# Gate/up PSUM banks and their SBUF staging buffers chosen by running block parity across token tiles

A Trainium2 kernel in raw Bass, reviewed for correctness before it was run.

## The reference

~~~python
import numpy as np
import jax
import jax.numpy as jnp
def _softmax(x, axis=-1):
    return jax.nn.softmax(x, axis=axis)
def _gelu(x):
    return jax.nn.gelu(x, approximate=True)
def _silu(x):
    return jax.nn.silu(x)
def _sigmoid(x):
    return jax.nn.sigmoid(x)
def _layernorm(x, axis=-1, eps=1e-05):
    m = jnp.mean(x, axis=axis, keepdims=True)
    v = jnp.var(x, axis=axis, keepdims=True)
    return (x - m) / jnp.sqrt(v + eps)
def _scatter_add(tgt, idx, src, axis=0):
    return tgt.at[idx].add(src)
def _segment_sum(src, seg, n):
    return jax.ops.segment_sum(src, seg, n)
kernel_name = 'mk_cond_resid_d2_seqx_r8_f7ff6c'
def setup_inputs(seed: int=0):
    np.random.seed(seed)
    _w = jnp.asarray
    def _rec_inputs():
        import jax
        import jax.numpy as jnp
        _rk = jax.random.key(seed)
        x = -0.0003929 + 0.9999 * jax.random.normal(jax.random.fold_in(_rk, 1), (128, 32, 512), jnp.float32)
        _lenS = 32 - jax.random.randint(jax.random.fold_in(_rk, 7), (128,), 0, max(1, 32 // 4) + 1, jnp.int32)
        _lenS2 = 32 - jax.random.randint(jax.random.fold_in(_rk, 8), (128,), 0, max(1, 32 // 4) + 1, jnp.int32)
        itok_B_78_3631 = jax.random.randint(jax.random.fold_in(_rk, 11), (128,), 78, 454, jnp.int32)
        itok_B_2_6 = jax.random.randint(jax.random.fold_in(_rk, 12), (128,), 2, 7, jnp.int32)
        return (x, itok_B_78_3631, itok_B_2_6)
    x, itok_B_78_3631, itok_B_2_6 = _rec_inputs()
    def _L0_cond_setup():
        import math
        import jax, jax.numpy as jnp
        import numpy as np
        B, H, N, L = (16, 32, 64, 512)
        DT_MIN, DT_MAX = (0.001, 0.1)
        def _get_kernel(log_dt, C, log_A_real, A_imag, length):
            dt = jnp.exp(log_dt)
            Cc = C[..., 0] + 1j * C[..., 1]
            A = -jnp.exp(log_A_real) + 1j * A_imag
            dtA = A * dt[:, None]
            Ct = Cc * (jnp.exp(dtA) - 1.0) / A
            P = dtA[:, :, None] * jnp.arange(length, dtype=jnp.float32)
            K = 2.0 * jnp.einsum('hn,hnl->hl', Ct, jnp.exp(P)).real
            return K
        key = jax.random.key(seed)
        ks = jax.random.split(key, 5)
        u = jax.random.normal(ks[0], (B, H, L), dtype=jnp.float32)
        log_dt = jax.random.uniform(ks[1], (H,), dtype=jnp.float32) * (math.log(DT_MAX) - math.log(DT_MIN)) + math.log(DT_MIN)
        C = jax.random.normal(ks[2], (H, N, 2), dtype=jnp.float32)
        log_A_real = jnp.log(0.5 * jnp.ones((H, N), dtype=jnp.float32))
        A_imag = math.pi * jnp.broadcast_to(jnp.arange(N, dtype=jnp.float32), (H, N))
        D = jax.random.normal(ks[3], (H,), dtype=jnp.float32)
        length = jax.random.randint(ks[4], (B,), 1, L + 1, dtype=jnp.int32)
        return {'u': u, 'log_dt': log_dt, 'C': C, 'log_A_real': log_A_real, 'A_imag': A_imag, 'D': D, 'length': length}
    _L0_cond_all = _L0_cond_setup()
    _L0_cond_in = {k: v for k, v in _L0_cond_all.items() if k in ('log_dt', 'C', 'log_A_real', 'A_imag', 'D')}
    del _L0_cond_all
    def _L1_cond_setup():
        import jax, jax.numpy as jnp
        import numpy as np
        B, N, H, F = (4, 64, 512, 1376)
        L, R, RANK = (1, 16, 16)
        SCALE = 0.5
        key = jax.random.key(seed)
        ks = jax.random.split(key, 12)
        nrm = lambda k, shape, fan: jax.random.normal(k, shape, jnp.float32) * fan ** (-0.5)
        inp = {'x': jax.random.normal(ks[0], (B, N, H), jnp.float32), 'W_gate': nrm(ks[1], (F, H), H), 'W_up': nrm(ks[2], (F, H), H), 'W_down': nrm(ks[3], (H, F), F), 'A_gate': nrm(ks[4], (L, R, RANK, H), H), 'B_gate': nrm(ks[5], (L, R, F, RANK), RANK), 'A_up': nrm(ks[6], (L, R, RANK, H), H), 'B_up': nrm(ks[7], (L, R, F, RANK), RANK), 'A_down': nrm(ks[8], (L, R, RANK, F), F), 'B_down': nrm(ks[9], (L, R, H, RANK), RANK), 'lora_indices': jax.random.randint(ks[10], (B,), 0, R), 'layer_idx': 0}
        return inp
    _L1_cond_all = _L1_cond_setup()
    _L1_cond_in = {k: v for k, v in _L1_cond_all.items() if k in ('W_gate', 'W_up', 'W_down', 'A_gate', 'B_gate', 'A_up', 'B_up', 'A_down', 'B_down')}
    del _L1_cond_all
    return {'x': x, 'itok_B_78_3631': itok_B_78_3631, 'itok_B_2_6': itok_B_2_6, 'L0_cond_log_dt': _L0_cond_in['log_dt'], 'L0_cond_C': _L0_cond_in['C'], 'L0_cond_log_A_real': _L0_cond_in['log_A_real'], 'L0_cond_A_imag': _L0_cond_in['A_imag'], 'L0_cond_D': _L0_cond_in['D'], 'L1_cond_W_gate': _L1_cond_in['W_gate'], 'L1_cond_W_up': _L1_cond_in['W_up'], 'L1_cond_W_down': _L1_cond_in['W_down'], 'L1_cond_A_gate': _L1_cond_in['A_gate'], 'L1_cond_B_gate': _L1_cond_in['B_gate'], 'L1_cond_A_up': _L1_cond_in['A_up'], 'L1_cond_B_up': _L1_cond_in['B_up'], 'L1_cond_A_down': _L1_cond_in['A_down'], 'L1_cond_B_down': _L1_cond_in['B_down']}
def reference(x, itok_B_78_3631, itok_B_2_6, L0_cond_log_dt, L0_cond_C, L0_cond_log_A_real, L0_cond_A_imag, L0_cond_D, L1_cond_W_gate, L1_cond_W_up, L1_cond_W_down, L1_cond_A_gate, L1_cond_B_gate, L1_cond_A_up, L1_cond_B_up, L1_cond_A_down, L1_cond_B_down):
    import jax
    import jax.numpy as jnp
    def _L0_cond_ref(u, log_dt, C, log_A_real, A_imag, D, length):
        import math
        import jax, jax.numpy as jnp
        import numpy as np
        B, H, N, L = (16, 32, 64, 512)
        DT_MIN, DT_MAX = (0.001, 0.1)
        def _get_kernel(log_dt, C, log_A_real, A_imag, length):
            dt = jnp.exp(log_dt)
            Cc = C[..., 0] + 1j * C[..., 1]
            A = -jnp.exp(log_A_real) + 1j * A_imag
            dtA = A * dt[:, None]
            Ct = Cc * (jnp.exp(dtA) - 1.0) / A
            P = dtA[:, :, None] * jnp.arange(length, dtype=jnp.float32)
            K = 2.0 * jnp.einsum('hn,hnl->hl', Ct, jnp.exp(P)).real
            return K
        Bq, Hq, Lq = u.shape
        K = _get_kernel(log_dt, C, log_A_real, A_imag, Lq)
        n = 2 * Lq
        kf = jnp.fft.rfft(K, n=n)
        uf = jnp.fft.rfft(u, n=n)
        y = jnp.fft.irfft(uf * kf[None], n=n)[..., :Lq]
        y = y + u * D[:, None]
        mask = (jnp.arange(Lq)[None, :] < length[:, None]).astype(u.dtype)
        return y * mask[:, None, :]
    def _L1_cond_ref(x, W_gate, W_up, W_down, A_gate, B_gate, A_up, B_up, A_down, B_down, lora_indices, layer_idx):
        import jax, jax.numpy as jnp
        import numpy as np
        B, N, H, F = (4, 64, 512, 1376)
        L, R, RANK = (1, 16, 16)
        SCALE = 0.5
        def lora_add(base, inp, A, B):
            Ab = A[layer_idx][lora_indices]
            Bb = B[layer_idx][lora_indices]
            t = jnp.einsum('bri,bni->bnr', Ab, inp)
            return base + jnp.einsum('bor,bnr->bno', Bb, t) * SCALE
        gate = lora_add(jnp.einsum('bnh,fh->bnf', x, W_gate), x, A_gate, B_gate)
        up = lora_add(jnp.einsum('bnh,fh->bnf', x, W_up), x, A_up, B_up)
        act = jax.nn.silu(gate) * up
        down = lora_add(jnp.einsum('bnf,hf->bnh', act, W_down), act, A_down, B_down)
        return down
    x = x + _L0_cond_ref(x, L0_cond_log_dt, L0_cond_C, L0_cond_log_A_real, L0_cond_A_imag, L0_cond_D, itok_B_78_3631)
    x = x + _L1_cond_ref(x, L1_cond_W_gate, L1_cond_W_up, L1_cond_W_down, L1_cond_A_gate, L1_cond_B_gate, L1_cond_A_up, L1_cond_B_up, L1_cond_A_down, L1_cond_B_down, itok_B_2_6, 0)
    return x
_drawn_inputs = setup_inputs
def setup_inputs(seed=0):
    import zlib
    import numpy as np
    out = dict(_drawn_inputs(seed))
    spreads = {'L0_cond_log_A_real': (-0.6931471824645996, 0.2)}
    factors = {}
    for name, (base, spread) in spreads.items():
        noise = np.random.default_rng([zlib.crc32(name.encode()), seed]).standard_normal(out[name].shape)
        drawn = base * np.exp(spread * noise) if base else spread * noise
        out[name] = jnp.asarray(drawn.astype(out[name].dtype))
    for name, factor in factors.items():
        out[name] = (out[name] * factor).astype(out[name].dtype)
    return out
~~~

## The kernel before

This version failed with a data race:

~~~text
PsumBankConflict: PSUM bank conflict (core 0): Activation READ(ps) and the earlier PE WRITE(ps) both use PSUM bank 0, partitions 0-31, and nothing orders them: the earlier instruction is PE instruction #890 and engine Activation is only synchronized with PE instructions through #870. Two engines may not access one 2048-byte PSUM bank within the same 32-partition quadrant at the same time, reads included and whether or not their bytes overlap (here partitions 0-127 on PE and 0-95 on Activation): the bank is one single-ported RAM per partition and the hardware does not arbitrate. On trn2 the NEFF runs to completion and NRT reports TRAINIUM_NC_ERROR_TYPE_PSUM_COLLISION (NRT_EXEC_COMPLETED_WITH_ERR, code 1004), a colliding read can return corrupted data and a colliding Activation or DVE write is mostly dropped; measured for every pairing of a PE write, an Activation read or write and a DVE read or write in one block, clean across quadrants and across banks. Order the two with a semaphore wait, or put them on different banks. (neuron-cc's scheduler fences such pairs, in a pass concourse does not run; Tile serializes the accesses to each PSUM bank.)
Prior Instruction I-2105 :  PE Matmult out=[dt.float32@ps_set:[[4096, 128], [1, 256]]] in=[dt.float16@xstage_set+3584:[[4096, 128], [1, 256]], dt.float16@w_hi_set+2752:[[16640, 128], [1, 128]]] start_tensor_calc=False stop_tensor_calc=False tile_size=(128, 128) tile_position=(0, 0) 
[cut]
~~~

~~~python
from contextlib import ExitStack
import concourse.bass as bass
from concourse import mybir
F32 = mybir.dt.float32
F16 = mybir.dt.float16
I32 = mybir.dt.int32
ALU = mybir.AluOpType
ACT = mybir.ActivationFunctionType
P = 128
NB, NH, NL = 128, 32, 512
NST = 64
FF = 1376
R = 16
NAD = 16
KL = NL // P
FT = (FF + P - 1) // P
FLAST = FF - (FT - 1) * P
FH0 = 6 * P
FH1 = FF - FH0
FHS = [FH0, FH1]
CA, CC = 16, 32
KROW = NL + P
NW = 2 * KL * FF + FT * NL
WD0 = 2 * KL * FF
WCH = NW // NH
TB = 8
NT = NB // TB
TOK = TB * NH
Q = TOK // P
assert NW % NH == 0
S_X, S_W, S_T, S_ACT, S_T2 = 8.0, 256.0, 4.0, 4.0, 2.0
G_SCALE = S_X * S_W
O_SCALE = S_ACT * S_W
assert S_T * S_W == 0.5 * G_SCALE and S_T2 * S_W == 0.5 * O_SCALE
TWO_PI = 6.283185307179586
PI_HI, PI_MID = 6.28125, 0.0019350051879882812
PI_LO = TWO_PI - PI_HI - PI_MID
LN2 = 0.6931471805599453
LN2_HI = 0.693145751953125
LN2_LO = LN2 - LN2_HI
MAGIC = 12582912.0
EXP_C = [1 / 5040, 1 / 720, 1 / 120, 1 / 24, 1 / 6, 0.5, 1.0, 1.0]
NLA = 2 * KL * R * NAD // 2
LPARTS = [("A", h, NLA) for h in range(2)]
LPARTS += [("B", (blk, gu), FF) for blk in range(2) for gu in range(2)]
LPARTS += [("Ad", g, 4 * FT * R) for g in range(4)]
LPARTS += [("Bd", blk, NL) for blk in range(2)]
NLO = sum(n for _, _, n in LPARTS)
def build(nc, xt, wall, lora, ldt, lar, aim, cst, dvec, length, adapter, out):
    ctx = ExitStack()
    with ctx:
        def sb(name, shape, dt):
            return ctx.enter_context(nc.sbuf_tensor(name, shape, dt))
        def sem(name):
            return ctx.enter_context(nc.semaphore(name))
        krev = nc.dram_tensor("krev", [NH, KROW], F32, kind="Internal").ap()
        a_scr = nc.dram_tensor("a_scr", [NAD, P, 2, 2 * KL * R], F16, kind="Internal").ap()
        b_scr = nc.dram_tensor("b_scr", [NAD, 3, R, 2, FF], F16, kind="Internal").ap()
        ad_scr = nc.dram_tensor("ad_scr", [NAD, P, 2, FT * R], F16, kind="Internal").ap()
        bd_scr = nc.dram_tensor("bd_scr", [NAD, 2, R, 2, NL], F16, kind="Internal").ap()
        w_hi = sb("w_hi", [P, NW], F16)
        w_lo = sb("w_lo", [P, NW], F16)
        x1 = sb("x1", [P, KL, NH, NB], F32)
        up_lora = sb("up_lora", [P, 4 * 2 * FF], F16)
        lora_in = [up_lora[:, 4 * FF * i:4 * FF * i + 2 * FF].bitcast(F32) for i in range(2)]
        lora_hi = [up_lora[:, 4 * FF * i + 2 * FF:4 * FF * i + 3 * FF] for i in range(2)]
        lora_lo = [up_lora[:, 4 * FF * i + 3 * FF:4 * FF * i + 4 * FF] for i in range(2)]
        b_half = [up_lora[:, 0:8 * FH0].rearrange("p (j g f) -> p j g f", j=4, g=2),
                  up_lora[:, 8 * FH0:8 * FF].rearrange("p (j g f) -> p j g f", j=4, g=2)]
        a_buf = sb("a_buf", [P, TB, 2, KL, 2 * R], F16)
        ad_buf = sb("ad_buf", [P, TB, 2, FT, R], F16)
        bd_buf = sb("bd_buf", [P, Q, 2, NL], F16)
        xstage = sb("xstage", [P, 2, 2, KL, TB, NH], F16)
        wring = sb("wring", [P, 4, WCH], F32)
        act_hl = sb("act_hl", [P, FT, 2, TOK], F16)
        s_ring = act_hl[:, :, :, :].rearrange("p m e t -> p (m e t)")[:, 0:4 * 2 * NL].bitcast(F32)\
            .rearrange("p (s n) -> p s n", s=4)
        toep = xstage[:, 0].rearrange("p e k b h -> p (e k b h)").bitcast(F32).rearrange("p (s n) -> p s n", s=2)
        t_mov = sb("t_mov", [P, 2, 2, Q, P], F16)
        sg = sb("sg", [P, 2, TOK], F32)
        af = sb("af", [P, 2, TOK], F32)
        out_sb = sb("out_sb", [P, Q, NL], F32)
        mask = sg[:].rearrange("p a n -> p (a n)").rearrange("p (k b) -> p k b", k=KL)
        ym = out_sb
        sel = sb("sel", [P, Q * 2, R], F32)
        val = sb("val", [P, Q * 2, 3, R], F16)
        tt = sb("tt", [P, Q * 2, 2, 3 * R], F16)
        t2 = sb("t2", [P, Q, P], F16)
        t2a = sb("t2a", [P, Q, P], F16)
        ident = sb("ident", [P, P], F16)
        ident_x = sb("ident_x", [P, P], F16)
        pair_sel = sb("pair_sel", [P, 2], F32)
        half_pi = sb("half_pi", [P, 1], F32)
        wf = [w_hi[:, :].bitcast(F32), w_lo[:, :].bitcast(F32)]
        NE = CA + CC + 1
        NX = NH * NE
        def tmp(i, n0, shape):
            n = 1
            for s in shape:
                n *= s
            v = wf[i][:, n0:n0 + n]
            if len(shape) == 2:
                v = v.rearrange("p (a b) -> p a b", a=shape[0])
            return v
        theta = tmp(0, 0, [NH, NE])
        turns = tmp(0, NX, [NH, NE])
        sin_t = tmp(0, 2 * NX, [NH, NE])
        cos_t = tmp(0, 3 * NX, [NH, NE])
        mag_t = tmp(0, 4 * NX, [NH, NE])
        tab1 = tmp(1, 0, [NH, NE])
        tab2 = tmp(1, NX, [NH, NE])
        g1 = tmp(1, 2 * NX, [NH, CA])
        g2 = tmp(1, 2 * NX + NH * CA, [NH, CA])
        drow = tmp(1, 2 * NX + 2 * NH * CA, [NH, CC])
        ksb = tmp(1, 2 * NX + 2 * NH * CA + NH * CC, [NH, CC])
        at1 = 2 * NX + 2 * NH * CA + 2 * NH * CC
        lags = wf[1][:, at1:at1 + NE]
        ioti = wf[1][:, at1 + 64:at1 + 64 + KL * NB]
        leni = wf[1][:, at1 + 64 + KL * NB:at1 + 64 + KL * NB + NB].bitcast(I32)
        lenf = wf[1][:, at1 + 64 + KL * NB + NB:at1 + 64 + KL * NB + 2 * NB]
        at1 += 64 + KL * NB + 2 * NB
        zrow = wf[1][0:NH, at1:at1 + P]
        onehot = wf[1][0:1, at1 + P:at1 + P + CA]
        dval = wf[1][0:1, at1 + P + CA:at1 + P + CA + NH]
        small0 = at1 + P + CA + NH
        s0 = [0]
        def col(n=NH):
            s0[0] += n
            assert small0 + s0[0] <= NW // 2
            return wf[1][:, small0 + s0[0] - n:small0 + s0[0]]
        ex_in, ex_k, ex_r, ex_p, ex_o = [col(2 * NH) for _ in range(5)]
        a_im, c_re, c_im, a_re, d_re, d_im, e_re, e_im, w_re, w_im, den, ct_re, ct_im, u1, u2, coef_p, coef_q = \
            [col() for _ in range(17)]
        ps = ctx.enter_context(nc.psum_tensor("ps", [P, 8, 512], F32))
        s_par = sem("s_par")
        s_x = sem("s_x")
        s_pool = sem("s_pool")
        s_v = sem("s_v")
        s_a = sem("s_a")
        s_k = sem("s_k")
        s_kd = sem("s_kd")
        HB = 4
        s_s = [sem(f"s_s{i}") for i in range(HB)]
        s_r = sem("s_r")
        s_w = [sem(f"s_w{i}") for i in range(HB)]
        s_y = sem("s_y")
        s_ym = sem("s_ym")
        s_x1 = sem("s_x1")
        s_wh = sem("s_wh")
        s_wl = sem("s_wl")
        s_li = [sem(f"s_li{i}") for i in range(2)]
        s_lc = sem("s_lc")
        s_lo = [sem(f"s_lo{i}") for i in range(2)]
        s_ga = sem("s_ga")
        s_gb = [sem(f"s_gb{i}") for i in range(2)]
        s_gad = sem("s_gad")
        s_gbd = sem("s_gbd")
        s_xh = sem("s_xh")
        s_xl = sem("s_xl")
        s_ta = sem("s_ta")
        s_tt = sem("s_tt")
        s_tp = sem("s_tp")
        s_tm = sem("s_tm")
        s_sel = sem("s_sel")
        s_val = sem("s_val")
        s_t2h = sem("s_t2h")
        s_gu = sem("s_gu")
        s_sg = sem("s_sg")
        s_af = sem("s_af")
        s_ah = sem("s_ah")
        s_al = sem("s_al")
        s_d = sem("s_d")
        s_t2 = sem("s_t2")
        s_t2p = sem("s_t2p")
        s_t2a = sem("s_t2a")
        s_acc = sem("s_acc")
        s_ev0 = sem("s_ev0")
        s_ev1 = sem("s_ev1")
        s_out = sem("s_out")
        def wait(eng, s, v):
            if not isinstance(v, int) or v > 0:
                eng.wait_ge(s, v)
        block = ctx.enter_context(nc.Block())
        NPAR = 11
        N_STORE = {"A": 2, "B": 3, "Ad": 2, "Bd": 4}
        STORES = []
        for i, (kind, _, _) in enumerate(LPARTS):
            STORES.append((STORES[i - 2] if i >= 2 else 0) + N_STORE[kind])
        V_STEP = {}
        V_KSB = [0]
        def vector_part_a(dve, v):
            n = [0]
            def step(ins, name=None):
                n[0] += 1
                ins.then_inc(s_v, 1)
                dve.wait_ge(s_v, n[0])
                if name:
                    V_STEP[name] = n[0]
            def exp_poly(x, k, r, p, o):
                step(v.tensor_scalar(k, x, 1 / LN2, -125.0, ALU.mult, ALU.max))
                step(v.tensor_scalar(k, k, 126.0, MAGIC, ALU.min, ALU.add))
                step(v.tensor_scalar(k, k, MAGIC, None, ALU.subtract))
                step(v.scalar_tensor_tensor(r, k, -LN2_HI, x, ALU.mult, ALU.add))
                step(v.scalar_tensor_tensor(r, k, -LN2_LO, r, ALU.mult, ALU.add))
                step(v.tensor_scalar(p, r, EXP_C[0], None, ALU.mult))
                for c in EXP_C[1:-1]:
                    step(v.scalar_tensor_tensor(p, p, c, r, ALU.add, ALU.mult))
                step(v.tensor_scalar(o.bitcast(I32), k, 127.0, 8388608.0, ALU.add, ALU.mult))
                step(v.scalar_tensor_tensor(o, p, 1.0, o, ALU.add, ALU.mult))
            def bc(x, m):
                return x.unsqueeze(2).to_broadcast([x.shape[0], NH, m])
            dve.wait_ge(s_par, 16 * NPAR)
            dve.wait_ge(s_pool, 12)
            step(v.tensor_copy(lenf, leni))
            step(v.tensor_tensor(mask, lenf.unsqueeze(1).to_broadcast([P, KL, NB]),
                                 ioti.rearrange("p (k b) -> p k b", k=KL), ALU.is_gt))
            step(v.memset(drow[0:1], 0.0))
            step(v.tensor_copy(drow[0:1, :, CC - 1], dval))
            step(v.memset(tt[:], 0.0))
            step(v.memset(pair_sel[:], 0.0))
            for b in range(4):
                step(v.memset(pair_sel[32 * b:32 * b + 32, b % 2:b % 2 + 1], 1.0))
            step(v.memset(t2[:], 0.0))
            exp_poly(ex_in, ex_k, ex_r, ex_p, ex_o)
            dt = ex_o[:, 0:NH]
            step(v.tensor_tensor(d_im, a_im, dt, ALU.mult))
            lagb = lags.unsqueeze(1).to_broadcast([P, NH, NE])
            step(v.tensor_tensor(theta, bc(d_im, NE), lagb, ALU.mult))
            step(v.tensor_scalar(turns, theta, 1 / TWO_PI, MAGIC, ALU.mult, ALU.add))
            step(v.tensor_scalar(turns, turns, MAGIC, None, ALU.subtract))
            for c in (PI_HI, PI_MID, PI_LO):
                step(v.scalar_tensor_tensor(theta, turns, -c, theta, ALU.mult, ALU.add))
            step(v.tensor_scalar(theta, theta, 3.1415925, -3.1415925, ALU.min, ALU.max), "theta")
            step(v.scalar_tensor_tensor(turns, theta, -1.0, theta, ALU.mult, ALU.max), "abs_theta")
            step(v.tensor_scalar(a_re, ex_o[:, NH:2 * NH], -1.0, None, ALU.mult))
            step(v.tensor_tensor(d_re, a_re, dt, ALU.mult))
            step(v.tensor_tensor(mag_t, bc(d_re, NE), lagb, ALU.mult), "mag")
            exp_poly(d_re, ex_k[:, 0:NH], ex_r[:, 0:NH], ex_p[:, 0:NH], ex_o[:, 0:NH])
            dve.wait_ge(s_a, 3)
            last = NE - 1
            step(v.tensor_tensor(e_re, ex_o[:, 0:NH], cos_t[:, :, last], ALU.mult))
            step(v.tensor_tensor(e_im, ex_o[:, 0:NH], sin_t[:, :, last], ALU.mult))
            step(v.tensor_scalar(e_re, e_re, 1.0, None, ALU.subtract))
            step(v.tensor_tensor(u1, a_re, a_re, ALU.mult))
            step(v.tensor_tensor(u2, a_im, a_im, ALU.mult))
            step(v.tensor_tensor(u1, u1, u2, ALU.add))
            step(v.reciprocal(den, u1))
            step(v.tensor_tensor(u1, e_re, a_re, ALU.mult))
            step(v.tensor_tensor(u2, e_im, a_im, ALU.mult))
            step(v.tensor_tensor(u1, u1, u2, ALU.add))
            step(v.tensor_tensor(w_re, u1, den, ALU.mult))
            step(v.tensor_tensor(u1, e_im, a_re, ALU.mult))
            step(v.tensor_tensor(u2, e_re, a_im, ALU.mult))
            step(v.tensor_tensor(u1, u1, u2, ALU.subtract))
            step(v.tensor_tensor(w_im, u1, den, ALU.mult))
            step(v.tensor_tensor(u1, c_re, w_re, ALU.mult))
            step(v.tensor_tensor(u2, c_im, w_im, ALU.mult))
            step(v.tensor_tensor(ct_re, u1, u2, ALU.subtract))
            step(v.tensor_tensor(u1, c_re, w_im, ALU.mult))
            step(v.tensor_tensor(u2, c_im, w_re, ALU.mult))
            step(v.tensor_tensor(ct_im, u1, u2, ALU.add))
            top, low = slice(0, NST), slice(NST, 2 * NST)
            step(v.tensor_scalar(coef_p[top], ct_re[top], 2.0, None, ALU.mult))
            step(v.tensor_scalar(coef_p[low], ct_im[low], -2.0, None, ALU.mult))
            step(v.tensor_scalar(coef_q[top], ct_im[top], -2.0, None, ALU.mult))
            step(v.tensor_scalar(coef_q[low], ct_re[low], -2.0, None, ALU.mult))
            step(v.tensor_tensor(tab1, mag_t, sin_t, ALU.mult))
            step(v.tensor_tensor(tab2, mag_t, cos_t, ALU.mult))
            step(v.tensor_tensor(g1, bc(coef_p, CA), tab2[:, :, 0:CA], ALU.mult))
            step(v.tensor_tensor(g2, bc(coef_q, CA), tab1[:, :, 0:CA], ALU.mult))
            step(v.tensor_tensor(g1, g1, g2, ALU.add))
            step(v.tensor_copy(tab1[top, :, CA:CA + CC], tab2[top, :, CA:CA + CC]), "factors")
            dve.wait_ge(s_k, 1)
            step(v.tensor_copy(ksb[0:CA].rearrange("p h c -> p (h c)"),
                               ps[0:CA, 4:6, :].rearrange("p a n -> p (a n)")))
            V_KSB[0] = n[0]
        @block.vector
        def _(dve):
            v = nc.vector
            vector_part_a(dve, v)
            def head(h, j):
                dve.wait_ge(s_y, h + 1)
                v.tensor_tensor(ym[:, j % 2, :], ps[:, j % 2, :], mask.rearrange("p k b -> p (k b)"),
                                ALU.mult).then_inc(s_ym, 1)
                dve.wait_ge(s_wh, h + 1)
                v.scalar_tensor_tensor(w_lo[:, bass.ds(h * WCH, WCH)], wring[:, j, :], S_W,
                                       w_hi[:, bass.ds(h * WCH, WCH)], ALU.mult, ALU.subtract).then_inc(s_wl, 1)
                xs = x1[:, :, bass.ds(h, 1), :].rearrange("p k a b -> p k (a b)")
                dve.wait_ge(s_ym, h + 1)
                v.tensor_tensor(xs, xs, ym[:, j % 2, :].rearrange("p (k b) -> p k b", k=KL),
                                ALU.add).then_inc(s_x1, 1)
            dve.wait_ge(s_x, 16 * (NH // HB))
            with dve.Fori(0, NH // HB) as g:
                for j in range(HB):
                    head(g * HB + j, j)
            dve.wait_ge(s_x1, NH)
            def stage_lo(t, par):
                dve.wait_ge(s_xh, t + 1)
                for k in range(KL):
                    v.scalar_tensor_tensor(xstage[:, par, 1, k].rearrange("p b h -> p h b"),
                                           x1[:, k, :, bass.ds(t * TB, TB)], S_X,
                                           xstage[:, par, 0, k].rearrange("p b h -> p h b"),
                                           ALU.mult, ALU.subtract).then_inc(s_xl, 1)
            def lora_pairs(t):
                dve.wait_ge(s_ta, t + 1)
                for b in range(4):
                    rows = slice(32 * b, 32 * b + 32)
                    v.tensor_scalar(sel[rows].rearrange("p (q g) r -> p q (g r)", q=Q),
                                    ps[rows, 7, 0:Q * P].rearrange("p (q n) -> p q n", q=Q)
                                    [:, :, 2 * R * b:2 * R * b + 2 * R],
                                    S_T / G_SCALE, None, ALU.mult).then_inc(s_sel, 1)
                dve.wait_ge(s_sel, (t + 1) * 4)
                v.tensor_copy(val[:, :, 0, :], sel[:]).then_inc(s_val, 1)
                v.tensor_copy(val[:, :, 2, :], sel[:]).then_inc(s_val, 1)
                dve.wait_ge(s_val, t * 3 + 2)
                v.scalar_tensor_tensor(val[:, :, 1, :], sel[:], 1.0, val[:, :, 0, :], ALU.mult,
                                       ALU.subtract).then_inc(s_val, 1)
                dve.wait_ge(s_val, t * 3 + 3)
                wait(dve, s_tp, t)
                for j in range(2):
                    v.tensor_scalar(tt[:, :, j, :], val[:].rearrange("p n e r -> p n (e r)"),
                                    pair_sel[:, j:j + 1], None, ALU.mult).then_inc(s_tt, 1)
            def lora_down(t):
                dve.wait_ge(s_d, (t + 1) * FT)
                wait(dve, s_t2p, t)
                for b in range(4):
                    rows = slice(32 * b, 32 * b + 32)
                    v.tensor_scalar(t2[rows, :, 2 * R * b:2 * R * b + R], ps[rows, 4:6, R * b:R * b + R],
                                    S_T2 / O_SCALE, None, ALU.mult).then_inc(s_t2h, 1)
                dve.wait_ge(s_t2h, (t + 1) * 4)
                for b in range(4):
                    rows = slice(32 * b, 32 * b + 32)
                    v.scalar_tensor_tensor(t2[rows, :, 2 * R * b + R:2 * R * (b + 1)],
                                           ps[rows, 4:6, R * b:R * b + R], S_T2 / O_SCALE,
                                           t2[rows, :, 2 * R * b:2 * R * b + R],
                                           ALU.mult, ALU.subtract).then_inc(s_t2, 1)
            def down_turned(t):
                dve.wait_ge(s_t2p, t + 1)
                wait(dve, s_acc, t)
                v.tensor_copy(t2a[:], ps[:, 6, 0:P].bitcast(F16).rearrange("p (q n) -> p q n", q=Q))\
                    .then_inc(s_t2a, 1)
            def evacuate(t):
                dve.wait_ge(s_acc, t + 1)
                wait(dve, s_out, t * 16)
                v.tensor_scalar(out_sb[:, 1, :], ps[:, 3, :], 1 / O_SCALE, None, ALU.mult).then_inc(s_ev1, 1)
            def block_act(t, m):
                n = t * FT + m
                rows = slice(0, min(P, FF - m * P))
                dve.wait_ge(s_sg, n + 1)
                v.scalar_tensor_tensor(af[rows, m % 2], ps[rows, m % 2, TOK:2 * TOK], S_ACT / G_SCALE,
                                       sg[rows, m % 2], ALU.mult, ALU.mult).then_inc(s_af, 1)
                dve.wait_ge(s_ah, n + 1)
                v.tensor_tensor(act_hl[rows, m, 1], af[rows, m % 2], act_hl[rows, m, 0],
                                ALU.subtract).then_inc(s_al, 1)
            def tile(t, par, first, last):
                for m in range(FT):
                    block_act(t, m)
                    if m == 0 and not first:
                        lora_down(t - 1)
                    if m == 1 and not first:
                        down_turned(t - 1)
                    if m == 2 and not first:
                        evacuate(t - 1)
                    if m == 3 and not last:
                        stage_lo(t + 1, 1 - par)
                    if m == 6 and not last:
                        lora_pairs(t + 1)
            stage_lo(0, 0)
            lora_pairs(0)
            tile(0, 0, True, False)
            with dve.Fori(0, (NT - 2) // 2) as g:
                tile(g * 2 + 1, 1, False, False)
                tile(g * 2 + 2, 0, False, False)
            tile(NT - 1, 1, False, True)
            lora_down(NT - 1)
            down_turned(NT - 1)
            evacuate(NT - 1)
        @block.scalar
        def _(act):
            s = nc.scalar
            act.wait_ge(s_v, V_STEP["theta"])
            s.activation(sin_t, theta, ACT.Sin).then_inc(s_a, 1)
            act.wait_ge(s_v, V_STEP["abs_theta"])
            s.activation(cos_t, turns, ACT.Sin, bias=half_pi[:, 0:1], scale=-1.0).then_inc(s_a, 1)
            act.wait_ge(s_v, V_STEP["mag"])
            s.activation(mag_t, mag_t, ACT.Exp).then_inc(s_a, 1)
            def head(g, j, first):
                h = g * HB + j
                act.wait_ge(s_s[j], 16 * (g + 1))
                if not first:
                    act.wait_ge(s_y, h - 1)
                s.activation(toep[:, j % 2, :], s_ring[:, j, ::-1], ACT.Copy).then_inc(s_r, 1)
                act.wait_ge(s_w[j], 16 * (g + 1))
                s.activation(w_hi[:, bass.ds(h * WCH, WCH)], wring[:, j, :], ACT.Copy, scale=S_W).then_inc(s_wh, 1)
            act.wait_ge(s_k, 1)
            act.wait_ge(s_kd, 32)
            for j in range(HB):
                head(0, j, j < 2)
            with act.Fori(1, NH // HB) as g:
                for j in range(HB):
                    head(g, j, False)
            def stage_hi(t, par):
                if par == 0 and isinstance(t, int):
                    act.wait_ge(s_x1, NH)
                    act.wait_ge(s_wl, NH)
                else:
                    wait(act, s_acc, t - 1)
                s.activation(xstage[:, par, 0].rearrange("p k b h -> p k h b"),
                             x1[:, :, :, bass.ds(t * TB, TB)], ACT.Copy, scale=S_X).then_inc(s_xh, 1)
            def pairs_turned(t, par):
                act.wait_ge(s_tp, t + 1)
                wait(act, s_gu, (t - 1) * FT)
                s.activation(t_mov[0:3 * 2 * R, par].rearrange("p g q n -> p (g q n)"),
                             ps[0:3 * 2 * R, 6, 0:2 * P].bitcast(F16), ACT.Copy).then_inc(s_tm, 1)
            def evacuate(t):
                act.wait_ge(s_acc, t + 1)
                wait(act, s_out, t * 16)
                s.activation(out_sb[:, 0, :], ps[:, 2, :], ACT.Copy, scale=1 / O_SCALE).then_inc(s_ev0, 1)
            def block_act(t, m):
                n = t * FT + m
                rows = slice(0, min(P, FF - m * P))
                act.wait_ge(s_gu, n + 1)
                wait(act, s_af, n - 1)
                s.activation(sg[rows, m % 2], ps[rows, m % 2, 0:TOK], ACT.Silu, scale=1 / G_SCALE).then_inc(s_sg, 1)
                act.wait_ge(s_af, n + 1)
                wait(act, s_d, n + 1 - FT)
                s.activation(act_hl[rows, m, 0], af[rows, m % 2], ACT.Copy).then_inc(s_ah, 1)
            def tile(t, par, first, last):
                for m in range(FT):
                    block_act(t, m)
                    if m == 2 and not first:
                        evacuate(t - 1)
                    if m == 3 and not last:
                        stage_hi(t + 1, 1 - par)
                    if m == 8 and not last:
                        pairs_turned(t + 1, 1 - par)
            stage_hi(0, 0)
            pairs_turned(0, 0)
            tile(0, 0, True, False)
            with act.Fori(0, (NT - 2) // 2) as g:
                tile(g * 2 + 1, 1, False, False)
                tile(g * 2 + 2, 0, False, False)
            tile(NT - 1, 1, False, True)
            evacuate(NT - 1)
        @block.tensor
        def _(pe):
            mm = nc.tensor.matmul
            pe.wait_ge(s_v, V_STEP["factors"])
            for i in range(2):
                mm(ps[0:CA, 4 + i, :], onehot, drow[0:1].rearrange("p h c -> p (h c)")[:, 512 * i:512 * i + 512],
                   start=True, stop=False, skip_group_check=True)
            for h in range(NH):
                c0 = CC * (h % 16)
                last = mm(ps[0:CA, 4 + h // 16, c0:c0 + CC], g1[:, h, :], tab1[:, h, CA:CA + CC],
                          start=False, stop=True, skip_group_check=True)
            last.then_inc(s_k, 1)
            def head(h, j, first):
                pe.wait_ge(s_r, h + 1)
                if not first:
                    pe.wait_ge(s_ym, h - 1)
                for lk in range(KL):
                    for mk in range(lk + 1):
                        last = mm(ps[:, j % 2, lk * P:(lk + 1) * P], toep[:, j % 2, (lk - mk) * P:(lk - mk + 1) * P],
                                  x1[:, mk, bass.ds(h, 1), :].rearrange("p a b -> p (a b)"),
                                  start=(mk == 0), stop=(mk == lk))
                last.then_inc(s_y, 1)
            pe.wait_ge(s_x, 16 * (NH // HB))
            for j in range(HB):
                head(j, j, j < 2)
            with pe.Fori(1, NH // HB) as g:
                for j in range(HB):
                    head(g * HB + j, j, False)
            def lora_a(t, par):
                pe.wait_ge(s_xl, (t + 1) * KL)
                pe.wait_ge(s_ga, 16 * TB * (t + 1))
                wait(pe, s_tt, t * 2)
                if isinstance(t, int) and t == 0:
                    pe.wait_ge(s_wl, NH)
                for q in range(Q):
                    for k in range(KL):
                        for xe, ae in ((0, 0), (0, 1), (1, 0)):
                            last = mm(ps[:, 7, q * P:(q + 1) * P],
                                      xstage[:, par, xe, k, 4 * q:4 * q + 4, :].rearrange("p b h -> p (b h)"),
                                      a_buf[:, 4 * q:4 * q + 4, ae, k, :],
                                      start=(k == 0 and xe == 0 and ae == 0), stop=(k == KL - 1 and xe == 1))
                last.then_inc(s_ta, 1)
            def turn_pairs(t):
                pe.wait_ge(s_tt, (t + 1) * 2)
                wait(pe, s_t2a, t - 1)
                for g in range(2):
                    for q in range(Q):
                        last = nc.tensor.transpose(ps[0:3 * 2 * R, 6, (g * Q + q) * 64:(g * Q + q) * 64 + 64].bitcast(F16),
                                                   tt[:, q * 2 + g].rearrange("p j n -> p (j n)"), ident[:])
                last.then_inc(s_tp, 1)
            def gate_up(t, par, m):
                n = t * FT + m
                f = min(P, FF - m * P)
                wait(pe, s_af, n - 1)
                if m == 0:
                    pe.wait_ge(s_tm, t + 1)
                if m * P == 0:
                    pe.wait_ge(s_gb[0], 16 * TB * (t + 1))
                if m * P == FH0:
                    pe.wait_ge(s_gb[1], 16 * TB * (t + 1))
                half = 1 if m * P >= FH0 else 0
                fo = m * P - half * FH0
                for g in range(2):
                    o = ps[0:f, m % 2, g * TOK:(g + 1) * TOK]
                    for k in range(KL):
                        c0 = (g * KL + k) * FF + m * P
                        for we, xe in ((0, 0), (0, 1), (1, 0)):
                            w = (w_hi, w_lo)[we]
                            mm(o, w[:, c0:c0 + f], xstage[:, par, xe, k].rearrange("p b h -> p (b h)"),
                               start=(k == 0 and we == 0 and xe == 0), stop=False)
                    for j in range(4):
                        last = mm(ps[0:f, m % 2, g * TOK + 64 * j:g * TOK + 64 * j + 64],
                                  b_half[half][0:3 * 2 * R, j, g, fo:fo + f],
                                  t_mov[0:3 * 2 * R, par, g, j // 2, 64 * (j % 2):64 * (j % 2) + 64],
                                  start=False, stop=(j == 3))
                last.then_inc(s_gu, 1)
            def down(t, m):
                kf = min(P, FF - m * P)
                pe.wait_ge(s_al, t * FT + m + 1)
                if m == 0:
                    pe.wait_ge(s_gad, 16 * TB * (t + 1))
                    wait(pe, s_ev0, t)
                    wait(pe, s_ev1, t)
                    wait(pe, s_t2, t * 4)
                for q in range(Q):
                    w = slice(WD0 + m * NL, WD0 + (m + 1) * NL)
                    for ae, we in ((0, 0), (0, 1), (1, 0)):
                        a = act_hl[0:kf, m, ae, q * P:(q + 1) * P]
                        first = m == 0 and ae == 0 and we == 0
                        mm(ps[:, 2 + q, :], a, (w_hi, w_lo)[we][0:kf, w], start=first, stop=False)
                        last = mm(ps[:, 4 + q, 0:4 * R], a, ad_buf[0:kf, 4 * q:4 * q + 4, we, m, :],
                                  start=first, stop=(m == FT - 1 and ae == 1))
                last.then_inc(s_d, 1)
            def turn_down(t):
                pe.wait_ge(s_t2, (t + 1) * 4)
                wait(pe, s_tm, t + 1)
                for q in range(Q):
                    last = nc.tensor.transpose(ps[:, 6, q * 64:q * 64 + 64].bitcast(F16), t2[:, q, :], ident[:])
                last.then_inc(s_t2p, 1)
            def finish(t, par):
                pe.wait_ge(s_t2a, t + 1)
                pe.wait_ge(s_gbd, 16 * TB * (t + 1))
                for q in range(Q):
                    for e in range(2):
                        mm(ps[:, 2 + q, :], t2a[:, q, :], bd_buf[:, q, e, :], start=False, stop=False)
                    for k in range(KL):
                        for e in range(2):
                            last = mm(ps[:, 2 + q, k * P:(k + 1) * P], xstage[:, par, e, k, 4 * q:4 * q + 4, :].rearrange("p b h -> p (b h)"),
                                      ident_x[:], start=False, stop=(k == KL - 1 and e == 1))
                last.then_inc(s_acc, 1)
            def tile(t, par, first, last):
                for m in range(FT):
                    gate_up(t, par, m)
                    if not first:
                        if m == 0:
                            down(t - 1, FT - 1)
                        if m == 1:
                            turn_down(t - 1)
                        if m == 2:
                            finish(t - 1, 1 - par)
                    if m == 6 and not last:
                        lora_a(t + 1, 1 - par)
                    if m == 8 and not last:
                        turn_pairs(t + 1)
                    for d in DOWN_AT.get(m, ()):
                        down(t, d)
            DOWN_AT = {4: (0, 1, 2), 5: (3, 4), 6: (5,), 7: (6,), 8: (7,), 9: (8,), 10: (9,)}
            lora_a(0, 0)
            turn_pairs(0)
            tile(0, 0, True, False)
            with pe.Fori(0, (NT - 2) // 2) as g:
                tile(g * 2 + 1, 1, False, False)
                tile(g * 2 + 2, 0, False, False)
            tile(NT - 1, 1, False, True)
            down(NT - 1, FT - 1)
            turn_down(NT - 1)
            finish(NT - 1, 1)
        @block.sync
        def _(sp):
            sp.dma_start(ex_in[:, 0:NH], ldt.partition_broadcast(P)).then_inc(s_par, 16)
            for i in range(2):
                h = slice(NST * i, NST * (i + 1))
                sp.dma_start(ex_in[h, NH:2 * NH], lar).then_inc(s_par, 16)
                sp.dma_start(a_im[h, :], aim).then_inc(s_par, 16)
                sp.dma_start(c_re[h, :], cst[0]).then_inc(s_par, 16)
                sp.dma_start(c_im[h, :], cst[1]).then_inc(s_par, 16)
            sp.dma_start(leni, length.partition_broadcast(P)).then_inc(s_par, 16)
            sp.dma_start(dval, dvec.unsqueeze(0)).then_inc(s_par, 16)
            for g in range(NH // HB):
                sp.dma_start(x1[:, :, g * HB:(g + 1) * HB, :],
                             xt[:, g].rearrange("p k (h b) -> p k h b", h=HB)).then_inc(s_x, 16)
            sp.wait_ge(s_pool, 1)
            sp.dma_start(krev[:, NL:KROW], zrow).then_inc(s_kd, 16)
            sp.wait_ge(s_v, V_KSB[0])
            sp.dma_start(krev[:, 0:NL].rearrange("h (a c) -> a h c", a=CA), ksb[0:CA]).then_inc(s_kd, 16)
            sp.wait_ge(s_kd, 32)
            def head_loads(h, slot, first):
                if not first:
                    sp.wait_ge(s_r, h - HB + 1)
                sp.dma_start(s_ring[:, slot, :], strip(h)).then_inc(s_s[slot], 16)
                if not first:
                    sp.wait_ge(s_wl, h - HB + 1)
                sp.dma_start(wring[:, slot, :], wall[:, bass.ds(h * WCH, WCH)]).then_inc(s_w[slot], 16)
            def strip(h):
                return bass.AP(krev.tensor, h * KROW, [[1, P], [1, NL]])
            for j in range(HB):
                head_loads(j, j, True)
            with sp.Fori(1, NH // HB) as g:
                for j in range(HB):
                    head_loads(g * HB + j, j, False)
            for i in range(2):
                sp.wait_ge(s_lo[i], 16 * STORES[len(LPARTS) - 2 + i])
            def indices(t):
                return [sp.value_load(adapter[:, bass.ds(t * TB + j, 1)], min_val=0, max_val=NAD - 1)
                        for j in range(TB)]
            def fetch_a(t):
                idx = indices(t)
                wait(sp, s_ta, t)
                for j, a in enumerate(idx):
                    sp.dma_start(a_buf[:, j].rearrange("p e k n -> p e (k n)"),
                                 a_scr[bass.ds(a, 1)].squeeze(0)).then_inc(s_ga, 16)
            def fetch_rest(t, prev):
                idx = indices(t)
                for half in range(2):
                    if prev:
                        sp.wait_ge(s_gu, (t - 1) * FT + (FH0 // P if half == 0 else FT))
                    f0 = FH0 * half
                    for j, a in enumerate(idx):
                        r0 = 3 * R * (j % 2)
                        sp.dma_start(b_half[half][r0:r0 + 3 * R, j // 2],
                                     b_scr[bass.ds(a, 1), :, :, :, f0:f0 + FHS[half]]
                                     .rearrange("a e r g f -> (a e r) g f")).then_inc(s_gb[half], 16)
                if prev:
                    sp.wait_ge(s_d, t * FT)
                for j, a in enumerate(idx):
                    sp.dma_start(ad_buf[:, j].rearrange("p e k n -> p e (k n)"),
                                 ad_scr[bass.ds(a, 1)].squeeze(0)).then_inc(s_gad, 16)
                if prev:
                    sp.wait_ge(s_acc, t)
                for j, a in enumerate(idx):
                    r0 = 2 * R * (j % 4)
                    sp.dma_start(bd_buf[r0:r0 + 2 * R, j // 4],
                                 bd_scr[bass.ds(a, 1)].rearrange("a e r g f -> (a e r) g f")).then_inc(s_gbd, 16)
            def store(t):
                sp.wait_ge(s_ev0, t + 1)
                sp.wait_ge(s_ev1, t + 1)
                sp.dma_start(out[bass.ds(t * TOK, TOK), :].rearrange("(q p) n -> p q n", q=Q), out_sb[:])\
                    .then_inc(s_out, 16)
            fetch_a(0)
            fetch_rest(0, False)
            fetch_a(1)
            fetch_rest(1, True)
            with sp.Fori(2, NT) as t:
                store(t - 2)
                fetch_a(t)
                fetch_rest(t, True)
            store(NT - 2)
            store(NT - 1)
            sp.wait_ge(s_out, 16 * NT)
        @block.gpsimd
        def _(pool):
            g = nc.gpsimd
            g.memset(zrow, 0.0).then_inc(s_pool, 1)
            g.iota(lags[:, 0:CA], [[-CC, CA]], base=CC * (CA - 1), channel_multiplier=0,
                   allow_small_or_imprecise_dtypes=True).then_inc(s_pool, 1)
            g.iota(lags[:, CA:CA + CC], [[-1, CC]], base=CC - 1, channel_multiplier=0,
                   allow_small_or_imprecise_dtypes=True).then_inc(s_pool, 1)
            g.memset(lags[:, CA + CC:NE], 1.0).then_inc(s_pool, 1)
            g.iota(ioti.rearrange("p (k b) -> p k b", k=KL), [[P, KL], [0, NB]], base=0, channel_multiplier=1,
                   allow_small_or_imprecise_dtypes=True).then_inc(s_pool, 1)
            g.memset(onehot, 0.0).then_inc(s_pool, 1)
            g.memset(ident[:], 0.0).then_inc(s_pool, 1)
            g.memset(ident_x[:], 0.0).then_inc(s_pool, 1)
            pool.wait_ge(s_pool, 8)
            g.memset(onehot[:, CA - 1:CA], 1.0).then_inc(s_pool, 1)
            for m, v in ((ident, 1.0), (ident_x, O_SCALE / S_X)):
                g.affine_select(out=m[:], in_=m[:], compare_op=ALU.not_equal, fill=v, base=0,
                                pattern=[[-1, P]], channel_multiplier=1).then_inc(s_pool, 1)
            g.memset(half_pi[:], TWO_PI / 4).then_inc(s_pool, 1)
            off = [sum(n for _, _, n in LPARTS[:i]) for i in range(len(LPARTS))]
            def load(i):
                if i >= 2:
                    pool.wait_ge(s_lc, 3 * (i - 1))
                n = LPARTS[i][2]
                pool.dma_start(lora_in[i % 2][:, 0:n], lora[:, off[i]:off[i] + n]).then_inc(s_li[i % 2], 16)
            load(0)
            load(1)
            for i, (kind, part, n) in enumerate(LPARTS):
                v, hi, lo = lora_in[i % 2][:, 0:n], lora_hi[i % 2][:, 0:n], lora_lo[i % 2][:, 0:n]
                pool.wait_ge(s_li[i % 2], 16 * (i // 2 + 1))
                g.tensor_scalar(v, v, S_W, None, ALU.mult).then_inc(s_lc, 1)
                if i >= 2:
                    pool.wait_ge(s_lo[i % 2], 16 * STORES[i - 2])
                pool.wait_ge(s_lc, 3 * i + 1)
                g.tensor_copy(hi, v).then_inc(s_lc, 1)
                pool.wait_ge(s_lc, 3 * i + 2)
                g.tensor_tensor(lo, v, hi, ALU.subtract).then_inc(s_lc, 1)
                if i + 2 < len(LPARTS):
                    load(i + 2)
                pool.wait_ge(s_lc, 3 * i + 3)
                if kind == "A":
                    a0 = part * (NAD // 2)
                    for e, src in enumerate((hi, lo)):
                        pool.dma_start(a_scr[a0:a0 + NAD // 2, :, e, :].rearrange("a p n -> p a n"),
                                       src.rearrange("p (a n) -> p a n", a=NAD // 2)).then_inc(s_lo[i % 2], 16)
                elif kind == "B":
                    blk, gu = part
                    for e, src in enumerate((hi, lo, hi)):
                        for_a = b_scr[8 * blk:8 * blk + 8, e, :, gu, :]
                        pool.dma_start(for_a, src).then_inc(s_lo[i % 2], 16)
                elif kind == "Ad":
                    for e, src in enumerate((hi, lo)):
                        pool.dma_start(ad_scr[4 * part:4 * part + 4, :, e, :].rearrange("a p n -> p a n"),
                                       src.rearrange("p (a n) -> p a n", a=4)).then_inc(s_lo[i % 2], 16)
                else:
                    for d in range(2):
                        for e, src in enumerate((hi, lo)):
                            pool.dma_start(bd_scr[8 * part:8 * part + 8, d, :, e, :], src).then_inc(s_lo[i % 2], 16)
def kernel(x, itok_B_78_3631, itok_B_2_6, L0_cond_log_dt, L0_cond_C, L0_cond_log_A_real, L0_cond_A_imag, L0_cond_D,
           L1_cond_W_gate, L1_cond_W_up, L1_cond_W_down, L1_cond_A_gate, L1_cond_B_gate, L1_cond_A_up,
           L1_cond_B_up, L1_cond_A_down, L1_cond_B_down):
    import numpy as np
    import concourse.bacc as bacc
    from concourse.bass_utils import run_bass_kernel_spmd
    def arr(a):
        return np.asarray(a)
    xt = arr(x).transpose(2, 1, 0).reshape(KL, P, NH // 4, 4 * NB).transpose(1, 2, 0, 3)
    wall = np.zeros((P, NW), np.float32)
    for g, w in enumerate((L1_cond_W_gate, L1_cond_W_up)):
        wall[:, g * KL * FF:(g + 1) * KL * FF] = arr(w).T.reshape(KL, P, FF).transpose(1, 0, 2).reshape(P, KL * FF)
    wd = np.zeros((FT * P, NL), np.float32)
    wd[:FF] = arr(L1_cond_W_down).T
    wall[:, WD0:] = wd.reshape(FT, P, NL).transpose(1, 0, 2).reshape(P, FT * NL)
    a_gu = np.stack([arr(L1_cond_A_gate)[0], arr(L1_cond_A_up)[0]])
    a_gu = a_gu.reshape(2, NAD, R, KL, P).transpose(4, 1, 3, 0, 2).reshape(P, 2, NLA)
    parts = [a_gu[:, 0], a_gu[:, 1]]
    b_t = [arr(b)[0].transpose(0, 2, 1).reshape(NAD * R, FF) for b in (L1_cond_B_gate, L1_cond_B_up)]
    parts += [b_t[gu][blk * P:(blk + 1) * P] for blk in range(2) for gu in range(2)]
    ad = np.zeros((NAD, R, FT * P), np.float32)
    ad[:, :, :FF] = arr(L1_cond_A_down)[0]
    ad = ad.reshape(NAD, R, FT, P).transpose(3, 0, 2, 1).reshape(P, 4, 4 * FT * R)
    parts += [ad[:, g] for g in range(4)]
    bd = arr(L1_cond_B_down)[0].transpose(0, 2, 1).reshape(NAD * R, NL)
    parts += [bd[:P], bd[P:]]
    ins = {
        "xt": xt, "wall": wall, "lora": np.concatenate(parts, axis=1),
        "ldt": arr(L0_cond_log_dt), "lar": arr(L0_cond_log_A_real).T, "aim": arr(L0_cond_A_imag).T,
        "cst": arr(L0_cond_C).transpose(2, 1, 0), "dvec": arr(L0_cond_D),
        "length": arr(itok_B_78_3631), "adapter": arr(itok_B_2_6).reshape(1, NB),
    }
    nc = bacc.Bacc("TRN2", target_bir_lowering=False, num_devices=1)
    arrays, aps = {}, {}
    for name, a in ins.items():
        a = np.ascontiguousarray(a)
        arrays[name] = a
        aps[name] = nc.dram_tensor(name, a.shape, mybir.dt.from_np(a.dtype), kind="ExternalInput").ap()
    y = nc.dram_tensor("y", (NB * NH, NL), F32, kind="ExternalOutput").ap()
    build(nc, out=y, **aps)
    r = run_bass_kernel_spmd(nc, [arrays], core_ids=[0])
    return r.results[0]["y"].reshape(NB, NH, NL)
~~~

## The change

The kernel applies the S4 convolution, then the LoRA gated MLP, over sixteen tiles of 256 tokens. Each tile has eleven feature blocks, which alternate between two PSUM banks. Because eleven is odd, choosing the bank by `m % 2` gave the last block of one tile and the first block of the next the same bank. The change chooses it by `(par + m) % 2` on the tensor, scalar and vector engines, so that consecutive blocks always alternate, and asserts that `FT` is odd.

~~~diff
--- before.py
+++ after.py
@@ -138,8 +138,9 @@
         s_v = sem("s_v")
         s_a = sem("s_a")
         s_k = sem("s_k")
         s_kd = sem("s_kd")
+        assert FT % 2 == 1
         HB = 4
         s_s = [sem(f"s_s{i}") for i in range(HB)]
         s_r = sem("s_r")
         s_w = [sem(f"s_w{i}") for i in range(HB)]
@@ -342,20 +343,21 @@
             def evacuate(t):
                 dve.wait_ge(s_acc, t + 1)
                 wait(dve, s_out, t * 16)
                 v.tensor_scalar(out_sb[:, 1, :], ps[:, 3, :], 1 / O_SCALE, None, ALU.mult).then_inc(s_ev1, 1)
-            def block_act(t, m):
+            def block_act(t, par, m):
                 n = t * FT + m
+                turn = (par + m) % 2
                 rows = slice(0, min(P, FF - m * P))
                 dve.wait_ge(s_sg, n + 1)
-                v.scalar_tensor_tensor(af[rows, m % 2], ps[rows, m % 2, TOK:2 * TOK], S_ACT / G_SCALE,
-                                       sg[rows, m % 2], ALU.mult, ALU.mult).then_inc(s_af, 1)
+                v.scalar_tensor_tensor(af[rows, turn], ps[rows, turn, TOK:2 * TOK], S_ACT / G_SCALE,
+                                       sg[rows, turn], ALU.mult, ALU.mult).then_inc(s_af, 1)
                 dve.wait_ge(s_ah, n + 1)
-                v.tensor_tensor(act_hl[rows, m, 1], af[rows, m % 2], act_hl[rows, m, 0],
+                v.tensor_tensor(act_hl[rows, m, 1], af[rows, turn], act_hl[rows, m, 0],
                                 ALU.subtract).then_inc(s_al, 1)
             def tile(t, par, first, last):
                 for m in range(FT):
-                    block_act(t, m)
+                    block_act(t, par, m)
                     if m == 0 and not first:
                         lora_down(t - 1)
                     if m == 1 and not first:
                         down_turned(t - 1)
@@ -415,20 +417,21 @@
             def evacuate(t):
                 act.wait_ge(s_acc, t + 1)
                 wait(act, s_out, t * 16)
                 s.activation(out_sb[:, 0, :], ps[:, 2, :], ACT.Copy, scale=1 / O_SCALE).then_inc(s_ev0, 1)
-            def block_act(t, m):
+            def block_act(t, par, m):
                 n = t * FT + m
+                turn = (par + m) % 2
                 rows = slice(0, min(P, FF - m * P))
                 act.wait_ge(s_gu, n + 1)
                 wait(act, s_af, n - 1)
-                s.activation(sg[rows, m % 2], ps[rows, m % 2, 0:TOK], ACT.Silu, scale=1 / G_SCALE).then_inc(s_sg, 1)
+                s.activation(sg[rows, turn], ps[rows, turn, 0:TOK], ACT.Silu, scale=1 / G_SCALE).then_inc(s_sg, 1)
                 act.wait_ge(s_af, n + 1)
                 wait(act, s_d, n + 1 - FT)
-                s.activation(act_hl[rows, m, 0], af[rows, m % 2], ACT.Copy).then_inc(s_ah, 1)
+                s.activation(act_hl[rows, m, 0], af[rows, turn], ACT.Copy).then_inc(s_ah, 1)
             def tile(t, par, first, last):
                 for m in range(FT):
-                    block_act(t, m)
+                    block_act(t, par, m)
                     if m == 2 and not first:
                         evacuate(t - 1)
                     if m == 3 and not last:
                         stage_hi(t + 1, 1 - par)
@@ -493,8 +496,9 @@
                                                    tt[:, q * 2 + g].rearrange("p j n -> p (j n)"), ident[:])
                 last.then_inc(s_tp, 1)
             def gate_up(t, par, m):
                 n = t * FT + m
+                turn = (par + m) % 2
                 f = min(P, FF - m * P)
                 wait(pe, s_af, n - 1)
                 if m == 0:
                     pe.wait_ge(s_tm, t + 1)
@@ -504,17 +508,17 @@
                     pe.wait_ge(s_gb[1], 16 * TB * (t + 1))
                 half = 1 if m * P >= FH0 else 0
                 fo = m * P - half * FH0
                 for g in range(2):
-                    o = ps[0:f, m % 2, g * TOK:(g + 1) * TOK]
+                    o = ps[0:f, turn, g * TOK:(g + 1) * TOK]
                     for k in range(KL):
                         c0 = (g * KL + k) * FF + m * P
                         for we, xe in ((0, 0), (0, 1), (1, 0)):
                             w = (w_hi, w_lo)[we]
                             mm(o, w[:, c0:c0 + f], xstage[:, par, xe, k].rearrange("p b h -> p (b h)"),
                                start=(k == 0 and we == 0 and xe == 0), stop=False)
                     for j in range(4):
-                        last = mm(ps[0:f, m % 2, g * TOK + 64 * j:g * TOK + 64 * j + 64],
+                        last = mm(ps[0:f, turn, g * TOK + 64 * j:g * TOK + 64 * j + 64],
                                   b_half[half][0:3 * 2 * R, j, g, fo:fo + f],
                                   t_mov[0:3 * 2 * R, par, g, j // 2, 64 * (j % 2):64 * (j % 2) + 64],
                                   start=False, stop=(j == 3))
                 last.then_inc(s_gu, 1)
~~~

## The check

The check is the build for the chip, then a run in the instruction-level simulator with its race detector on. The run must end, and the outputs must be finite and agree with the reference within bounds. The ways it can end:

A. it passes
B. a data race: two accesses to the same memory (SBUF, PSUM or DRAM) that nothing orders, a PSUM bank conflict among them
C. a semaphore race: a wait that different increments can meet, or an increment or clear that is not ordered with a wait and can change what the wait sees
D. deadlock or hang: instructions wait on each other for ever, whether the build finds the cycle, the simulator stops, or the run times out
E. NaN or inf turns up in an output or on the way
F. wrong values: finite, but they differ from the reference by more than the check allows
G. a read of memory that was never written or still holds another tile's data, or an access out of bounds
H. the build refuses the kernel: no space, an operand or instruction that the hardware rules do not allow, or a check of the builder such as low-precision accumulation
I. the chip stops the program with an error

## The review, before the run

**Banks 0 and 1.** `FT` is 11 and `n = 11t + m`, so `n` has the parity of `t + m`. `par` is `t % 2` at every call, including `g * 2 + 1` with 1 and `g * 2 + 2` with 0. `turn` is therefore `n % 2`.
- `gate_up` waits for `s_af >= n - 1`, which means the vector read of block n-2 is done. That read waited on `s_sg`, so the scalar read is done too.
- The reported pair, n=10 and n=11, now falls in banks 0 and 1. All three engines use the same `turn`.

**`sg` and `af`.** Scalar block n waits for `s_af >= n - 1` before it rewrites `sg[turn]`. Vector block n rewrites `af[turn]` after `s_ah >= n` from the previous block. Both are safe.

**`act_hl`.** `wait(act, s_d, n + 1 - FT)` means `down(t-1, m)` is done. The downs run in order 0..10, so the count is exact. The low half follows through `s_ah`.

**Banks 2 to 5.** `down(t, 0)` waits for `s_ev0 >= t`, `s_ev1 >= t` and `s_t2 >= 4t`. These cover both evacuations and the LoRA read. Safe.

**Bank 6.**
- `gate_up(t, 0)` waits for `s_tm >= t + 1` before `turn_down(t-1)` writes.
- `turn_pairs(t+1)` waits for `s_t2a >= t` before it writes.

**Bank 7.** `lora_a(t)` waits for `s_tt >= 2t`. Safe.

**`xstage`.** `stage_hi(t+1)` waits for `s_acc >= t`, so `finish(t-1)` has read that half. Safe.

**DMA buffers.** Each batch adds 128 and is issued only after the previous batch was consumed:
- `s_ta` guards `a_buf`.
- `s_gu` at 6 and 11 blocks guards the two `b_half` regions.
- `s_d` guards `ad_buf`, and `s_acc` guards `bd_buf`.

No wait can be met by a mix of two batches. `out_sb` is guarded by `s_out` and by `s_ev0`/`s_ev1`.

**Deadlock.** In tile t the sync queue needs `s_d >= 11t` after block 0 and `s_acc >= t` after block 2. It then needs the evacuations, and issues `fetch_a(t+1)` before `lora_a(t+1)` at block 6. No cycle was found. The last tile's tail counts come to 176 for `s_d` and 16 for `s_tm`.

**Reads and shapes.** The last block uses 96 rows throughout. `t_mov` and `b_half` are read only on rows 0..95, which are filled. `t2` and `tt` are zeroed first.

**Numerics.** The base split products are the usual three: hi·hi, hi·lo and lo·hi. The A, A-down and B-down paths are consistent.

The gate/up B path is not. It places three products along the contraction, with row `j*48 + e*16 + r` on both sides.
- The weights are stored by `for e, src in enumerate((hi, lo, hi))`, so e=0,1,2 hold B_hi, B_lo, B_hi.
- `lora_pairs` copies `sel` into `val[:, :, 0, :]` and `val[:, :, 2, :]`, and puts the remainder in `val[:, :, 1, :]`. So e=0,1,2 hold t_hi, t_lo, t_hi.
- `"p n e r -> p n (e r)"` and `"a e r g f -> (a e r) g f"` keep e aligned.
- The contraction is 2·B_hi·t_hi + B_lo·t_lo. With weights (hi, lo, hi) the values should be (hi, hi, lo).

The assertion `S_T * S_W == 0.5 * G_SCALE` (4·256 = 1024) already supplies the factor 0.5 for a single hi·hi product. Nothing halves it again, so the gate and up LoRA terms enter with weight about 1.0 instead of 0.5.

With A and B scaled by their fan-in, B·t is about as large as the base projection. Gate and up are therefore each off by about half their base size. The down result then moves by tens of percent, far beyond rounding. The values stay finite: eight times `x1` and four times the activation fit fp16 comfortably.

The earlier run stopped at the first tile boundary, so outputs had never been compared. The change does not touch this path. The `val`/`b_scr` pairing deserves the least trust.

Chances: A 4%, B 5%, C 1%, D 2%, E 1%, F 85%, G 1%, H 1%, I 0%.

Forecast: F

## The result

The version gave wrong values.

~~~text
output 0 (128, 32, 512): relative error 7.292e-01 (under 2e-2 is asked for); farthest at (22, 9, 134): 75.16638946533203 for 21.711448669433594
~~~

## The repair

A later version passed the same check. Against the failing version:

~~~diff
--- before.py
+++ after.py
@@ -713,7 +713,7 @@
                                        src.rearrange("p (a n) -> p a n", a=NAD // 2)).then_inc(s_lo[i % 2], 16)
                 elif kind == "B":
                     blk, gu = part
-                    for e, src in enumerate((hi, lo, hi)):
+                    for e, src in enumerate((hi, hi, lo)):
                         for_a = b_scr[8 * blk:8 * blk + 8, e, :, gu, :]
                         pool.dma_start(for_a, src).then_inc(s_lo[i % 2], 16)
                 elif kind == "Ad":
~~~

## Why

**The fault.** It lies in the gate/up LoRA path, in a line that the change does not touch. The line is `for e, src in enumerate((hi, lo, hi)):` in the gpsimd block. It stores the B weights in `b_scr` so that e = 0, 1, 2 hold B_hi, B_lo, B_hi.

The other factor is built in `lora_pairs`. `val[:, :, 0, :]` and `val[:, :, 2, :]` are both copies of `sel`, so they hold t_hi. `val[:, :, 1, :]` is `sel` minus slot 0, which is t_lo. The slots are therefore t_hi, t_lo, t_hi.

**How the slots meet.** `"p n e r -> p n (e r)"` and the transpose put slot e of the pair's half j on row 48j + 16e + r of `t_mov`. The fetch `"a e r g f -> (a e r) g f"` with `r0 = 3 * R * (j % 2)` puts slot e of B on the same row of `b_half`. The matmul sums over those rows, so the contraction gives

B_hi·t_hi + B_lo·t_lo + B_hi·t_hi = 2·B_hi·t_hi + B_lo·t_lo.

The sum needed is B_hi·t_hi + B_hi·t_lo + B_lo·t_hi.

**The scale.** Bank 7 holds 8·256·t = 2048·t, and `S_T / G_SCALE` is 4/2048, so `sel` is 4t. B carries 256. One full product is 1024·B·t, which is 0.5·`G_SCALE`·B·t, the reference's `SCALE` of 0.5. The doubled main product gives a LoRA weight of about 1.0. That error enters both gate and up, then `silu(gate) * up`, then the whole down projection. The result is finite and far off, which fits the reported relative error of 7.292e-01 against 2e-2.

**Why it surfaced only now.** The earlier run stopped in tile 1, before any output was compared. The PE instructions can be counted:
- 34 for the convolution kernel, 320 for the 32 heads, 28 for `lora_a(0)` and `turn_pairs(0)`.
- 352 for the gate/up blocks of tile 0, 28 for the next `lora_a` and `turn_pairs`, 120 for ten downs.

That makes 882. Instruction #890 is then the eighth matmul of tile 1, block 0. Taking out the 12 matmuls of `down(0, 9)` leaves #870, the last gate/up matmul of tile 0. Both numbers match the conflict message.

**The repair.** Its only line stores (hi, hi, lo). Against the values (t_hi, t_lo, t_hi) this gives exactly the three products needed. It is a cure of the arithmetic, and since nothing else differs, the passing run decides the cause.

The `turn` lines and `assert FT % 2 == 1` have nothing to do with the wrong values. The `turn` lines did clear the bank conflict: this version got as far as the comparison, and the repaired one, which keeps them, passed with the race detector on.

**Not settled.** The evidence does not show how the check forms its relative error, so the figure 0.729 is not derived here. Whether the missing cross terms alone would exceed the bound is also not shown. Leaving the store as it was and reordering `val` to (hi, hi, lo) should be equivalent (not run).

## On a chip

The same doubled product should reach the output on a chip (not run), and it raises no error of its own, because the fault is in which operands the program multiplies and not in timing. This rests on the code, and on the Trainium skill's page "TensorE: Matmul & The Clock Gate", which states that a matmul computes `lhsT.T @ rhs` and so sums over the paired rows.

## The review in hindsight

The review chose F and named the cause. The deciding step was to write out both three-slot orders side by side, B_hi, B_lo, B_hi against t_hi, t_lo, t_hi, and confirm that both rearranges keep e aligned. It then checked with `S_T * S_W == 0.5 * G_SCALE` that the factor 0.5 was already spent, so the doubled product could not be intended.

It also looked past the edited lines, on the ground that "The earlier run stopped at the first tile boundary, so outputs had never been compared". That statement holds: counting the PE instructions places #890 in tile 1, block 0.

Its correction, values (hi, hi, lo) against weights (hi, lo, hi), was on the other operand from the repair, but the three products are the same. Its estimate of "tens of percent" was for the down result; the reported 7.292e-01 is for the whole output, formed in a way not shown, and does not contradict it. No real flaw shows in the result.

## What to carry to other kernels

When a fix clears a race that stopped the run early, treat every value path as never yet compared, including lines the fix leaves alone. Where a three-product precision split is packed along the contraction, write out the slot order of both operands and multiply slot by slot: the result must be hi·hi once, hi·lo once and lo·hi once. Then follow the scale constants through one product, since a doubled main term can stay finite and trips no race check.
